# A change to a kernel

A Trainium2 kernel in raw Bass. Each change is traced through the code before it is run; then its result is given, and at the end why.

## The inputs

From the reference program:

~~~python
kernel_name = 'mk_cond_seq_d2_seqx_r8_b96f96'
~~~

The reference program's inputs, by name, type and shape:

~~~text
x: float32 [2, 512, 144]
cond_1152: float32 [2, 144]
L0_cond_ln1_w: float32 [144]
L0_cond_ln1_b: float32 [144]
L0_cond_wq: float32 [144, 144]
L0_cond_wk: float32 [144, 144]
L0_cond_wv: float32 [144, 144]
L0_cond_wo: float32 [144, 144]
L0_cond_wo_b: float32 [144]
L0_cond_ln2_w: float32 [144]
L0_cond_ln2_b: float32 [144]
L0_cond_fc1_w: float32 [144, 576]
L0_cond_fc1_b: float32 [576]
L0_cond_fc2_w: float32 [576, 144]
L0_cond_fc2_b: float32 [144]
L0_cond_ada_w: float32 [144, 864]
L0_cond_ada_b: float32 [864]
L1_cond_w_adaln: float32 [144, 864]
L1_cond_b_adaln: float32 [864]
L1_cond_w_qkv: float32 [144, 432]
L1_cond_b_qkv: float32 [432]
L1_cond_w_proj: float32 [144, 144]
L1_cond_b_proj: float32 [144]
L1_cond_w_gate: float32 [144, 4]
L1_cond_w1: float32 [4, 144, 576]
L1_cond_b1: float32 [4, 576]
L1_cond_w2: float32 [4, 576, 144]
L1_cond_b2: float32 [4, 144]
~~~

## The kernel

This version passes the check below. Parts that the changes do not touch are left out, as marked.

~~~python
import concourse.bass as bass
from concourse import mybir
from contextlib import ExitStack
fp32 = mybir.dt.float32
bf16 = mybir.dt.bfloat16
ALU = mybir.AluOpType
ACT = mybir.ActivationFunctionType
AX = mybir.AxisListType
P = 128
B, S, D = 2, 512, 144
T = S // P
C = B * T
NH, HD = 16, 9
G4 = 4
NHG = NH // G4
NPAIR = B * NH // 2
DT = D - P
NPART = 6
TR_ = NPART * DT
TB_ = TR_ + 3
HID = 4 * D
E = 4
# ... lines 23 to 32 left out
def two_blocks(nc, x, cond_t, consts, ada, rows, wqkv, w_tails, wo, w1, we_tails, w2, out):
    ctx = ExitStack()
    with ctx:
# ... lines 36 to 39 left out
        A_PROB, A_KT, A_QT, A_QK = 0, 16384, 16384 + 8192, 16384 + 8192 + 4096
# ... lines 41 to 52 left out
        hT = f32(o, C * P).rearrange("p (b s) -> p b s", b=B)
# ... lines 54 to 84 left out
        hm0 = f32(A_PROB, B * NM0 * S).rearrange("p (b m s) -> p b m s", b=B, m=NM0)
# ... lines 86 to 90 left out
        X = sb("X", [P, C, D])
        qkv = sb("qkv", [P, C, 3 * D])
        o_tok = sb("o_tok", [P, C, D])
# ... lines 94 to 99 left out
        w2g = sb("w2g", [P, B, NM0, D])
# ... lines 101 to 103 left out
        NC_ = (P, 4, 4, 4, NM0 + NM1, E)
        cst = sb("cst", [P, sum(NC_)])
        idf, cm, ct, pick, b1c, gate_m = [cst[:, sum(NC_[:n]):sum(NC_[:n + 1])] for n in range(6)]
# ... lines 107 to 113 left out
        ab_m = sb("ab_m", [P, 2, 2, 2, B])
        ab_t = sb("ab_t", [TR_, 2, 2, 2, B])
        st6 = sb("st6", [P, B, T, 6])
        mv = sb("mv", [P, B, T, 2])
        ln4 = sb("ln4", [P, 2, B, T])
# ... lines 119 to 132 left out
        oT = hT
        oTt = t_h
# ... lines 135 to 137 left out
        ps = ctx.enter_context(nc.psum_tensor("ps", [P, 8, 512], fp32))
        psb = [ps[:, n, :].bitcast(bf16) for n in range(8)]
        TRB, PVB = 7, 6
# ... lines 141 to 144 left out
        qkv_mm qkv_ev xb o_tr oT_ev oTt_ev proj_mm x_new fc1_mm gelu fc2_mm lg_mm route ln_tail gates_a bias2 moe_mm
        moe_acc fin""".split()
        s = {n: sem(n) for n in NAMES}
        AT = """st ex sm mx nstep tq tk evq evk pv oev ot ou on vs spv spa spp qz""".split()
# ... lines 149 to 157 left out
        def halves(eng, half, start):
# ... lines 159 to 163 left out
            for h in range(LOOP0 + LOOPN, NPAIR):
                half(0, h, True)
        def has(i, k, peeled, lo=0):
            return not peeled or lo <= 4 * i + k < NPAIR
        @block.sync
        def _(sp):
            sp.dma_start(X[:, 0:T, :], x[0:S, :].rearrange("(c p) d -> p c d", p=P)).then_inc(s["x_in0"], 16)
            sp.dma_start(ada_m[:, 0:NN], ada[0:P, 0:NN]).then_inc(s["ada1_in"], 16)
            sp.dma_start(ada_t[0:DT + 1, :], ada[P:D + 1, :]).then_inc(s["adat_in"], 16)
            sp.dma_start(cst[:, :], consts).then_inc(s["consts_in"], 16)
            sp.dma_start(X[:, T:C, :], x[S:B * S, :].rearrange("(c p) d -> p c d", p=P)).then_inc(s["x_in1"], 16)
            sp.dma_start(w_src[0:TB_, 0:3 * D], w_tails[:, 0:3 * D]).then_inc(s["wt_in"], 16)
            sp.dma_start(wq_m[:, :, :], wqkv.rearrange("l p f -> p l f")).then_inc(s["wq_in"], 16)
            sp.dma_start(ada_m[:, NN + NG:NA], ada[0:P, NN + NG:NA]).then_inc(s["adar_in"], 16)
            sp.dma_start(ada_g[:, 0:NG], ada[0:P, NN:NN + NG]).then_inc(s["adag_in"], 16)
            sp.dma_start(ada_g[0:DT + 1, NG:2 * NG], ada[P:D + 1, NN:NN + NG]).then_inc(s["adag_in"], 16)
            sp.dma_start(w_src[0:TB_, 3 * D:NW], w_tails[:, 3 * D:NW]).then_inc(s["wt2_in"], 16)
            sp.dma_start(w1d[:, :], w1[0:P, 0:HID]).then_inc(s["w1d_in"], 16)
            sp.dma_start(w2g[:, 1, 0:NM0 - 1, :], w2[0:(NM0 - 1) * P, :].rearrange("(m p) d -> p m d", p=P)).then_inc(s["w2d_in"], 16)
            sp.dma_start(w2g[0:64, 1, NM0 - 1, :], w2[(NM0 - 1) * P:HID, :]).then_inc(s["w2d_in"], 16)
# ... lines 184 to 186 left out
            sp.wait_ge(a[0]["on"], 16)
            sp.dma_start(e_src[0:TR_, :], we_tails).then_inc(s["et_in"], 16)
            sp.wait_ge(a[1]["tq"], NPAIR)
# ... lines 190 to 192 left out
            for c in range(C):
                sp.wait_ge(s["fin"], 2 * (c + 1))
                sp.dma_start(out[c * P:(c + 1) * P, :], X[:, c, :]).then_inc(s["out_done"], 16)
# ... lines 196 to 206 left out
        def _(pool):
            def rstd(n, b):
                pool.wait_ge(s["ln_ve"], 2 * n + b + 1)
                pool.tensor_tensor(ln4[:, 1, b, :], ln4[:, 0, b, :], minus_half[:, :], ALU.pow).then_inc(s["ln_y"], 1)
# ... lines 211 to 226 left out
            def fold_gates():
# ... lines 228 to 230 left out
                for b in range(B):
                    for l in range(2):
                        pool.tensor_tensor(wog_m[:, b, l, :], wog_m[:, 1, l, :], graw[:, 2 * l, b, :], ALU.mult).then_inc(s["gated"], 1)
                        pool.tensor_tensor(wog_t[:, b, l, :], wog_t[:, 1, l, :], graw[0:DT, 2 * l, b, :], ALU.mult).then_inc(s["gated"], 1)
                for b in range(B):
                    for n, sec in enumerate((0, 2, 1)):
                        pool.tensor_tensor(gbias[:, b, n, :], gbias[:, 1, n, :], graw[:, sec, b, :], ALU.mult).then_inc(s["gated"], 1)
                pool.wait_ge(s["gated"], 14)
            def fold_fc2():
                pool.wait_ge(s["w2d_in"], 32)
                for b in range(B):
                    for m in range(NM0):
                        r = P if m < NM0 - 1 else HID - P * (NM0 - 1)
                        pool.tensor_tensor(w2g[0:r, b, m, :], w2g[0:r, 1, m, :], graw[0:r, 1, b, :], ALU.mult).then_inc(s["gated"], 1)
            def add_bias(n):
                for c in range(C):
                    pool.tensor_tensor(X[:, c, :], X[:, c, :], gbias[:, c // T, n, :], ALU.add).then_inc(s["xb"], 1)
            for l in range(2):
# ... lines 249 to 254 left out
                def split_group(i, u, n):
                    at = 14 * n
                    for v4, r4, put, w in split_pool(pool, l, i, u):
# ... lines 258 to 262 left out
                        pool.tensor_tensor(r4, v4, put(p0[0]), ALU.subtract).then_inc(q["spp"], 1)
# ... lines 264 to 267 left out
                        pool.tensor_tensor(put(p2[0]), r4, put(p1[0]), ALU.subtract).then_inc(q["spp"], 1)
# ... lines 269 to 273 left out
                for u in range(B):
                    pool.wait_ge(s["qkv_ev"], 8 * l + 4 * u + 4)
# ... lines 276 to 281 left out
                pool.wait_ge(s["ln_z"], 32 * l + 16)
# ... lines 283 to 289 left out
                if l == 0:
                    pool.wait_ge(s["ln_ve"], 2 * l + 4)
                    pool.wait_ge(s["ln_y"], 4)
                    pool.memset(hR[TR_:TB_, :, :], 1.0).then_inc(s["ones_h"], 1)
                    pool.wait_ge(s["ones_h"], 1)
                    pool.memset(qk[:, 0].rearrange("p b t h c -> p (b t h) c")[:, :, MXC:MXC + 3], 0.0).then_inc(a[1]["qz"], 1)
                    pool.wait_ge(s["ln_z"], 32)
# ... lines 297 to 300 left out
        def _(act):
            act.dma_start(c_m[:, 0, :], cond_t[0:P, :]).then_inc(s["cond_in"], 16)
            act.dma_start(c_t[0:DT, 0, :], cond_t[P:D, :]).then_inc(s["cond_in"], 16)
            act.wait_ge(s["half_set"], 2)
            act.wait_ge(s["cond_in"], 32)
            act.activation(c_m[:, 1, :], c_m[:, 0, :], ACT.Exp, scale=-1.0).then_inc(s["silu_a"], 1)
            act.activation(c_t[0:DT, 1, :], c_t[0:DT, 0, :], ACT.Exp, scale=-1.0).then_inc(s["silu_a"], 1)
            def preload(func):
                act.activation(idle[:, 1:2], idle[:, 0:1], func).then_inc(s["table"], 1)
            def modulate(n, b):
                if n == 0:
                    act.wait_ge(s["mod_v"], 6)
# ... lines 313 to 326 stand in the diff
                q = a[l]
                modulate(2 * l, 0)
# ... lines 329 to 336 stand in the diff
                    for g in where[0][1:]:
                        act.activation(qk[:, kq, b, :, 0:G4, g * HD:(g + 1) * HD], v4, ACT.Copy).then_inc(q["spa"], 1)
                    act.wait_ge(q["spv"], 8 * b + 4 * kq + 2)
                    g = where[1][1]
                    act.activation(qk[:, kq, b, :, 0:G4, g * HD:(g + 1) * HD],
                                   spl[:, kq].rearrange("p t (h d) -> p t h d", h=G4), ACT.Copy).then_inc(q["spa"], 1)
                def projected(lo, hi):
                    for c in range(lo, hi):
                        act.wait_ge(s["qkv_mm"], 8 * l + c + 1)
                        act.activation(qkv[:, c, :], ps[:, QKV_BANK[c], 0:3 * D], ACT.Copy).then_inc(s["qkv_ev"], 1)
                def outputs_out(g):
                    act.wait_ge(q["pv"], 4 * g + 4)
                    if isinstance(g, int) and g >= 6:
                        act.wait_ge(q["ot"], g)
                    act.activation(oS[:, :], ps[:, output_bank(g), :], ACT.Copy).then_inc(q["oev"], 1)
                def half(i, k, peeled):
                    hg, b, pp = pos(i, k)
                    for j in range(T):
                        if has(i, k, peeled):
# ... lines 356 to 358 left out
                            act.activation(prob[:, b, 2 * pp:2 * pp + 2, j, :], ps[:, 2 * (j % 2):2 * (j % 2) + 2, :],
                                           ACT.Exp, scale=1.0 / 3.0).then_inc(q["ex"], 1)
                        if l == 0 and peeled and j == 0 and k in (0, 1, 2):
# ... lines 362 to 364 left out
                            to = (g_last[:, :, :].rearrange("p b d -> p (b d)") if n == 2 else
                                  we_tail[:, :].bitcast(fp32)[:, n * w:(n + 1) * w])
                            act.activation(to, ps[:, PVB, 0:w], ACT.Copy).then_inc(s["gates_a"], 1)
                        if j == 0 and k % 2 == 0 and (not peeled or 4 <= 4 * i + k):
                            outputs_out(2 * i + (k - 4) // 2)
                        if j == 0 and peeled and k == NPAIR - 1:
                            outputs_out(6)
                        if j == 0 and has(i, k + 3, peeled):
# ... lines 373 to 377 left out
                            for hh in range(2):
                                act.activation(kT[64 * hh:64 * hh + 64, b3, bass.ds(4 * hg3 + 2 * p3 + hh, 1), :],
                                               psb[TRB][64 * hh:64 * hh + 64, 0:S].rearrange("p (a s) -> p a s", a=1),
                                               ACT.Copy).then_inc(q["evk"], 1)
                            act.activation(qT[:, b3, bass.ds(2 * hg3 + p3, 1), :],
                                           psb[TRB][:, S:2 * S].rearrange("p (a s) -> p a s", a=1),
                                           ACT.Copy).then_inc(q["evk"], 1)
                if l == 1:
                    preload(ACT.Exp)
# ... lines 387 to 394 stand in the diff
                copies(1, 0, Q_PART)
# ... lines 396 to 407 stand in the diff
                    for n in range(B * NM0):
                        b, m = divmod(n, NM0)
                        r = P if m < NM0 - 1 else HID - P * (NM0 - 1)
                        act.wait_ge(s["fc1_mm"], n + 1)
                        act.activation(hm0[0:r, b, m, :], ps[0:r, 4 + n % 4, :], ACT.Gelu, bias=b1c[0:r, m:m + 1]).then_inc(s["gelu"], 1)
                        if n == NM0 - 1:
                            modulate(1, 1)
                else:
                    for n in range(B * NM1):
                        b, m = divmod(n, NM1)
                        if n == UP0:
                            modulate(3, 1)
# ... lines 420 to 423 left out
                        act.activation(hm1[b][:, m, :], ps[:, 4 + n % 4, :], ACT.Gelu_apprx_tanh,
                                       bias=b1c[:, NM0 + m:NM0 + m + 1]).then_inc(s["gelu"], 1)
        @block.vector
        def _(v):
            def parts_of_weights(src, ta, tb, tc, dst, name, at, rows=TR_):
                v.tensor_copy(ta, src).then_inc(s[name], 1)
                v.wait_ge(s[name], at + 1)
                v.scalar_tensor_tensor(tb, ta, pick[0:rows, 2:3], src, ALU.mult, ALU.add).then_inc(s[name], 1)
# ... lines 432 to 434 left out
                v.scalar_tensor_tensor(dst, tc, pick[0:rows, 3:4], tb, ALU.mult, ALU.add).then_inc(s[name], 1)
            def silu():
                v.wait_ge(s["silu_a"], 2)
                v.tensor_scalar(c_m[:, 2, :], c_m[:, 1, :], 1.0, None, ALU.add).then_inc(s["silu_v"], 1)
                v.tensor_scalar(c_t[0:DT, 2, :], c_t[0:DT, 1, :], 1.0, None, ALU.add).then_inc(s["silu_v"], 1)
                v.wait_ge(s["silu_v"], 2)
                v.reciprocal(c_m[:, 3, :], c_m[:, 2, :]).then_inc(s["silu_v"], 1)
                v.reciprocal(c_t[0:DT, 3, :], c_t[0:DT, 2, :]).then_inc(s["silu_v"], 1)
                v.wait_ge(s["silu_v"], 4)
                v.wait_ge(s["one_v"], 1)
                v.tensor_tensor(c_m[:, 4, :], c_m[:, 0, :], c_m[:, 3, :], ALU.mult).then_inc(s["silu_v"], 1)
                v.tensor_tensor(c_t[0:DT, 4, :], c_t[0:DT, 0, :], c_t[0:DT, 3, :], ALU.mult).then_inc(s["silu_v"], 1)
            def stats(n, b):
                for t in range(T):
                    if n == 0:
                        v.wait_ge(s[f"x_in{b}"], 16)
                    else:
                        v.wait_ge(s["x_new"], 8 * (n - 1) + b * T + t + 1)
                    v.bn_stats(st6[:, b, t, :], X[:, b * T + t, :]).then_inc(s["ln_stats"], 1)
                for t in range(T):
                    v.wait_ge(s["ln_stats"], 8 * n + 4 * b + t + 1)
                    v.bn_aggr(mv[:, b, t, :], st6[:, b, t, :]).then_inc(s["ln_aggr"], 1)
                v.wait_ge(s["ln_aggr"], 8 * n + 4 * b + 4)
                v.tensor_scalar(ln4[:, 0, b, :], mv[:, b, :, 1], EPS[n // 2], None, ALU.add).then_inc(s["ln_ve"], 1)
# ... lines 459 to 470 stand in the diff
                v.wait_ge(s["ln_tail"], 4 * n + 2 * b + 2)
                v.scalar_tensor_tensor(t_b[0:TR_, b, :], t_a[0:TR_, b, :], pick[0:TR_, 0:1], t_h[0:TR_, b, :],
                                       ALU.mult, ALU.add).then_inc(s["ln_r"], 1)
                v.wait_ge(s["ln_r"], at + 1)
                v.tensor_copy(t_c[0:TR_, b, :], t_b[0:TR_, b, :]).then_inc(s["ln_r"], 1)
                v.wait_ge(s["ln_r"], at + 2)
                v.scalar_tensor_tensor(hR[0:TR_, b, :], t_c[0:TR_, b, :], pick[0:TR_, 1:2], t_b[0:TR_, b, :],
# ... lines 478 to 484 stand in the diff
                for sc, ab, col, o, r in halves_:
                    v.tensor_scalar(ab[:, 0, n, 0, :], sc[:, n, :], col[0:r, 2 * n:2 * n + 1], None, ALU.mult).then_inc(s["mod_v"], 1)
                    v.scalar_tensor_tensor(ab[:, 0, n, 1, :], sc[:, n, :], col[0:r, 2 * n + 1:2 * n + 2],
# ... lines 488 to 494 stand in the diff
                cs, n = slice(lo, hi), hi - lo
                parts_of_weights(w_src[0:TB_, cs], w_a[0:TB_, 0:n], w_b[0:TB_, 0:n], w_c[0:TB_, 0:n], w_tail[0:TB_, cs], "wt_v", at, TB_)
            v.memset(c_t[0:DT + 1, 4, :], 1.0).then_inc(s["one_v"], 1)
            kz = kT.rearrange("p b (r two) s -> p (b r) two s", two=2)
# ... lines 499 to 513 stand in the diff
            for l in range(2):
# ... lines 515 to 523 stand in the diff
                    split_tails(0, 3 * D, NW)
                    v.wait_ge(s["silu_v"], 6)
                    v.tensor_copy(cb_m, c_m[:, 4, :].rearrange("p (b o) -> p b o", o=1).to_broadcast([P, B, P])).then_inc(s["cb_v"], 1)
                    v.tensor_copy(cb_t[0:DT + 1], c_t[:, 4, :].rearrange("p (b o) -> p b o", o=1).to_broadcast([DT + 1, B, P])).then_inc(s["cb_v"], 1)
                def first_group(b):
                    v.wait_ge(s["qkv_ev"], 8 * l + 4 * b + 4)
                    for kq, where in ((0, Q_PART), (1, K_PART)):
# ... lines 531 to 539 left out
                        v.tensor_tensor(r4, v4, put(where[0][0]), ALU.subtract).then_inc(q["spv"], 1)
# ... lines 541 to 543 left out
                        v.tensor_tensor(put(where[2][0]), r4, put(where[1][0]), ALU.subtract).then_inc(q["spv"], 1)
                def outputs_read(g):
                    v.wait_ge(q["ot"], g + 1)
                    if isinstance(g, int) and g >= 6:
                        v.wait_ge(q["on"], 2 * g)
                    v.tensor_copy(ou[:, :, :, :], ps[:, TRB, :].rearrange("p (t h c) -> p t h c", t=T, h=G4)[:, :, :, 0:1 + HD]).then_inc(q["ou"], 1)
                def over_sum(g):
                    v.wait_ge(q["ou"], g + 1)
                    v.reciprocal(rc[:, :, :], ou[:, :, :, 0]).then_inc(q["on"], 1)
                def scaled(g, hg, b):
                    v.wait_ge(q["on"], 2 * g + 1)
                    v.tensor_tensor(o_tok[:, b * T:(b + 1) * T, bass.ds(hg * (G4 * HD), G4 * HD)].rearrange("p t (h d) -> p t h d", h=G4),
                                    ou[:, :, :, 1:1 + HD],
                                    rc[:, :, :].rearrange("p t (h o) -> p t h o", o=1).to_broadcast([P, T, G4, HD]),
                                    ALU.mult).then_inc(q["on"], 1)
                def half(i, k, peeled):
# ... lines 560 to 565 left out
                    do_o = k % 2 == 1 and (not peeled or 5 <= n4 < NPAIR - 1)
# ... lines 567 to 569 left out
                    for n in range(8):
                        if has(i, k + 2, peeled):
                            v.wait_ge(q["sm"], 32 * i + 8 * (k + 2) + n + 1)
                            v.reduce_max(mx[:, k % 2, n // 2, n % 2:n % 2 + 1], ps[:, 4 + n % 2, :], AX.X).then_inc(q["mx"], 1)
# ... lines 574 to 579 left out
                        if do_q and n == 0:
                            v.wait_ge(q["mx"], 32 * i + 8 * (k + 1) + 8)
                            v.tensor_scalar(qm[:, :, :, MXC], m1, -1.0, None, ALU.mult).then_inc(q["nstep"], 1)
                        if do_q and n == 1:
                            v.wait_ge(q["nstep"], at + 1)
                            v.scalar_tensor_tensor(nmx[:, :, :], m1, -1.0, qm[:, :, :, MXC], ALU.mult, ALU.subtract).then_inc(q["nstep"], 1)
# ... lines 586 to 588 left out
                        if do_q and n == 3:
                            v.wait_ge(q["nstep"], at + 3)
                            v.tensor_tensor(qm[:, :, :, MXC + 2], nmx[:, :, :], qm[:, :, :, MXC + 1], ALU.subtract).then_inc(q["nstep"], 1)
# ... lines 592 to 595 left out
                    if peeled and n4 >= NPAIR - 2:
                        g = n4 - NPAIR + 7
                        outputs_read(g)
# ... lines 599 to 607 stand in the diff
                half(0, -2, True)
                def projected(b):
# ... lines 610 to 624 stand in the diff
                stats(n, 1)
                tails(n, 0)
                normalise(n, 1)
                if l == 1:
                    tails(3, 1)
                else:
                    def expert_tails(lo, hi):
                        for e in range(lo, hi):
                            cs = slice(e * HID, (e + 1) * HID)
                            if e:
                                v.wait_ge(s["et_v"], 4 * e)
                            parts_of_weights(e_src[0:TR_, cs], e_a[0:TR_], e_b[0:TR_], e_c[0:TR_], we_tail[0:TR_, cs], "et_v", 4 * e)
                    def mlp_out(lo, hi):
# ... lines 638 to 644 stand in the diff
                    mlp_out(0, 2)
                    tails(1, 1)
                    mlp_out(2, T)
                    stats(2, 0)
                    expert_tails(2, 3)
                    normalise(2, 0)
                    expert_tails(3, E)
                    tails(2, 0)
                    mlp_out(T, C)
                    stats(2, 1)
                    normalise(2, 1)
# ... lines 656 to 662 left out
            v.reduce_max(sm[:, 0, :], lg[:, :, :], AX.X).then_inc(s["moe_acc"], 1)
            v.wait_ge(s["moe_acc"], 1)
            v.tensor_tensor(lw[:, :, :], lg[:, :, :], sm[:, 0, :].rearrange("p (c o) -> p c o", o=1).to_broadcast([P, C, E]),
                            ALU.subtract).then_inc(s["route"], 1)
# ... lines 667 to 673 left out
            for e in range(E):
# ... lines 675 to 678 left out
                chain(v.tensor_tensor(big[:, 1, :, e, :], big[:, 1, :, e, :],
                                      below[:, e:e + 1, :].to_broadcast([P, C, E]), ALU.mult))
            chain(v.tensor_tensor(big[:, 2, :, :, :], big[:, 0, :, :, :], big[:, 1, :, :, :], ALU.add))
            chain(v.reduce_sum(cw[:, :, :], big[:, 2, :, :, :], AX.X))
            chain(v.tensor_scalar(cw[:, :, :], cw[:, :, :], 2.0, None, ALU.is_lt))
            v.wait_ge(s["route"], 3)
            chain(v.tensor_tensor(cw[:, :, :], cw[:, :, :], lw[:, :, :], ALU.mult))
            chain(v.reduce_sum(sm[:, 1, :], cw[:, :, :], AX.X))
            chain(v.reciprocal(sm[:, 2, :], sm[:, 1, :]))
            chain(v.tensor_tensor(cw[:, :, :], cw[:, :, :], sm[:, 2, :].rearrange("p (c o) -> p c o", o=1).to_broadcast([P, C, E]), ALU.mult))
            v.wait_ge(s["we_in"], 48)
            for e in range(E):
                for c in range(C):
                    if e == 0:
                        v.tensor_scalar(acc[:, c, :], b2_row[:, 0, :], cw[:, c, 0:1], None, ALU.mult).then_inc(s["bias2"], 1)
                    else:
                        v.wait_ge(s["bias2"], E + (e - 1) * C + c + 1)
                        v.scalar_tensor_tensor(acc[:, c, :], b2_row[:, e, :], cw[:, c, e:e + 1], acc[:, c, :],
                                               ALU.mult, ALU.add).then_inc(s["bias2"], 1)
            for c in range(C):
                v.wait_ge(s["bias2"], E + (E - 1) * C + c + 1)
                for e in range(E):
# ... lines 701 to 704 left out
                    v.scalar_tensor_tensor(acc[:, c, :], ps[:, e, 0:D],
                                           cw[:, c, e:e + 1], acc[:, c, :], ALU.mult, ALU.add).then_inc(s["moe_acc"], 1)
                v.wait_ge(s["moe_acc"], r + (c + 1) * E)
                v.tensor_tensor(acc[:, c, :], acc[:, c, :], g_last[:, c // T, :], ALU.mult).then_inc(s["fin"], 1)
                v.wait_ge(s["fin"], 2 * c + 1)
                v.tensor_tensor(X[:, c, :], acc[:, c, :], X[:, c, :], ALU.add).then_inc(s["fin"], 1)
        @block.tensor
# ... lines 712 to 718 stand in the diff
                    cs = slice(o + m * D, o + m * D + P)
                    mm(ps[:, bank, at:at + B], ada_m[:, cs], c_m[:, 4, :], start=True, stop=False)
                    mm(ps[:, bank, at:at + B], ada_t[0:DT + 1, cs], c_t[:, 4, :], start=False, stop=True)
                for m in range(2):
                    at = 16 + (4 * l + 2 * n + m) * B
                    cs = slice(o + 2 * D + m * TR_, o + 2 * D + (m + 1) * TR_)
                    mm(ps[0:TR_, bank, at:at + B], ada_m[:, cs], c_m[:, 4, :], start=True, stop=False)
                    last = mm(ps[0:TR_, bank, at:at + B], ada_t[0:DT + 1, cs], c_t[:, 4, :], start=False, stop=True)
                return last
# ... lines 728 to 730 left out
            columns(0, 0).then_inc(s["mod_mm"], 1)
            def gate_row(n):
# ... lines 733 to 735 left out
                to = ps[:, PVB, (n % 3) * D:(n % 3 + 1) * D]
                mm(to, cb_m[:, b, :], ada_g[:, g * D:(g + 1) * D], start=True, stop=False)
                mm(to, cb_t[0:DT + 1, b, :], ada_g[0:DT + 1, NG + g * D:NG + (g + 1) * D],
                   start=False, stop=True).then_inc(s["gate_mm"], 1)
            def transpose_z(n, b):
                pe.wait_ge(s["ln_z"], 16 * n + 8 * b + 4)
# ... lines 742 to 763 stand in the diff
                else:
                    pe.wait_ge(s["gelu"], B * NM0)
                    pe.wait_ge(s["ones_h"], 1)
                def project(lo, hi):
# ... lines 768 to 787 stand in the diff
                        return
                    if not (peeled and n3 == 0):
                        pe.wait_ge(q["evk"], 12 * i + 3 * (k + 3))
# ... lines 791 to 794 left out
                    if peeled and n3 < 4:
# ... lines 796 to 802 left out
                        pe.wait_ge(s["qkv_ev"], 8 * l + 4 * b3 + 4)
# ... lines 804 to 806 left out
                def ready_max(i, k, peeled):
                    if not has(i, k + 1, peeled):
                        return
                    pe.wait_ge(q["nstep"], 16 * i + 4 * (k + 1) + 4)
                    if peeled and k % 2 == 1 and k + 3 >= NPAIR:
# ... lines 812 to 822 stand in the diff
                    last.then_inc(q["ot"], 1)
                def head_outputs(m, g, u):
                    c, h0 = m // 2, (m % 2) * (S // 2)
                    bank = output_bank(g)
                    if m == 0:
# ... lines 828 to 832 left out
                        if bank != PVB:
                            pe.wait_ge(q["mx"], 8 * NPAIR)
                        elif not (isinstance(g, int) and g == 0):
                            pe.wait_ge(q["oev"], g)
                    if m % 2 == 0:
                        pe.wait_ge(q["ex"], 8 * g + 5 + c)
                    for h in range(G4):
                        last = mm(ps[32 * h:32 * h + 32, bank, h0:h0 + S // 2], vS[:, u, c, h, :],
                                  prob[:, u, h, c, h0:h0 + S // 2], start=(m == 0), stop=(c == T - 1),
                                  tile_position=(0, 32 * h), skip_group_check=True)
                    if m % 2:
                        last.then_inc(q["pv"], 1)
                def half(i, k, peeled):
# ... lines 846 to 851 left out
                    def score_for_max(j, hh):
# ... lines 853 to 855 left out
                        mm(ps[:, 4 + hh, :], qT[:, b2, bass.ds(2 * hg2 + p2, 1), j * P:(j + 1) * P],
                           kT[:, b2, bass.ds(4 * hg2 + 2 * p2 + hh, 1), :], start=True, stop=True).then_inc(q["sm"], 1)
                    kq_at = 3 if peeled and k == -1 else 0
                    def transposes_kq():
                        if has(i, k + 3, peeled):
                            if not has(i, k + 2, peeled):
                                ready_kq(i, k, peeled)
                            for w, kq in ((0, 1), (1, 0)):
                                for t in range(T):
                                    last = pe.transpose(psb[TRB][:, w * S + t * P:w * S + (t + 1) * P],
                                                        qk[:, kq, b3, t, bass.ds(4 * hg3 + 2 * p3, 2), :], idb[:, :])
                            last.then_inc(q["tk"], 1)
                    def scores_less_max(j):
                        if j == 0:
                            pe.wait_ge(q["evq"], n4 + 1)
                        if not (peeled and n4 == 0 and j < 2):
                            pe.wait_ge(q["ex"], 16 * i + 4 * k + j - 1)
                        for hh in range(2):
                            last = mm(ps[:, 2 * (j % 2) + hh, :],
                                      kT[:, b, bass.ds(4 * hg + 2 * pp + hh, 1), j * P:(j + 1) * P],
                                      qT[:, b, bass.ds(2 * hg + pp, 1), :], start=True, stop=True)
                        last.then_inc(q["st"], 1)
# ... lines 878 to 880 left out
                    for j in range(T):
                        if has(i, k + 2, peeled):
                            if j == 0:
                                pe.wait_ge(q["evk"], 12 * i + 3 * (k + 3))
                                if l == 0 and peeled and k == -2:
                                    pe.wait_ge(s["mod_v"], MODV)
# ... lines 887 to 901 left out
                        if peeled and k >= NPAIR - 2:
                            if j == 3 and k == NPAIR - 2:
                                outputs_to_tokens(5)
                            if j == 2 and k == NPAIR - 1:
# ... lines 906 to 911 stand in the diff
                            u = ((k - 2 - odd) // 2) % 2
                            for m in ((6, 7) if sl == 7 else (sl - 1,)):
# ... lines 914 to 916 left out
                        if j == 2 and has(i, k + 1, peeled):
                            if not has(i, k + 2, peeled):
                                ready_max(i, k, peeled)
                            for t in range(T):
                                last = pe.transpose(psb[TRB][:, t * P:(t + 1) * P],
                                                    qk[:, 0, b1, t, bass.ds(4 * hg1 + 2 * p1, 2), :], idb[:, :])
# ... lines 923 to 938 stand in the diff
                    for c in range(b * T, (b + 1) * T):
# ... lines 940 to 957 stand in the diff
                if l == 0:
# ... lines 959 to 965 stand in the diff
                            n = b * NM0 + m
                            r = P if m < NM0 - 1 else HID - P * (NM0 - 1)
# ... lines 968 to 987 stand in the diff
                    transpose_z(1, 1)
                    mlp_down(0)
                    mlp_up(1)
                    transpose_z(2, 0)
                    mlp_down(1)
                else:
                    pe.wait_ge(s["we_in"], 48)
                    pe.wait_ge(s["et_v"], 4 * E)
                    pe.wait_ge(s["x_new"], 24)
# ... lines 997 to 1006 stand in the diff
                        for c in range(C):
                            b, t = divmod(c, T)
                            mm(ps[:, 0, c * E:(c + 1) * E], hT[:, b, t * P:(t + 1) * P], gate_m[:, :], start=True, stop=False)
                            last = mm(ps[:, 0, c * E:(c + 1) * E], hR[0:TR_, b, t * P:(t + 1) * P],
                                      w_tail[0:TR_, 6 * D + HID:NW], start=False, stop=True)
                        last.then_inc(s["lg_mm"], 1)
                    def down(b):
                        for c in range(b * T, (b + 1) * T):
                            t = c % T
                            for e in range(E):
# ... lines 1017 to 1021 left out
                                while lo < hi:
# ... lines 1023 to 1025 left out
                                    last = mm(ps[:, e, 0:D],
                                              hm1[b][r0:r1, m, t * P:(t + 1) * P], w2e[r0:r1, m, :],
                                              start=(lo == e * HID), stop=(lo + r1 - r0 == hi))
                                    lo += r1 - r0
                                last.then_inc(s["moe_mm"], 1)
# ... lines 1031 to 1037 stand in the diff
                    up(1, 0, NM1)
# ... lines 1039 to 1044 stand in the diff
ROUTE = 1 + 3 * E + 7
_INS = ["x", "cond_t", "consts", "ada", "rows", "wqkv", "w_tails", "wo", "w1", "we_tails", "w2"]
def _lay_out(i):
# ... lines 1048 to 1061 left out
    part = np.repeat(np.arange(NPART), DT)
# ... lines 1063 to 1078 left out
    consts[0:TR_, P + 4:P + 8] = tail(ln)
# ... lines 1080 to 1083 left out
    bias = np.zeros((3, w_tails.shape[1]), np.float32)
    bias[:, 3 * D:6 * D] = f[L1 + "b_qkv"]
    return {
# ... lines 1087 to 1089 left out
        "w_tails": np.concatenate([w_tails, bias]),
# ... lines 1091 to 1109 left out
~~~

## The check

Each version is built for the chip and then run in the instruction-level simulator with its race detector on. The run must end, and the outputs must be finite and agree with the reference within bounds. A version can fail by a data race, a semaphore race, a deadlock, NaN or inf, wrong values, a read of memory that it has not written, or a refusal by the build. The simulator fills memory that was never written with NaN and refuses most reads of bytes that still belong to an earlier tile.

## Change 1, to the kernel above

~~~diff
--- before.py
+++ after.py
@@ -313,14 +313,14 @@
                 elif n == 1:
                     act.wait_ge(s["mod_v"], MODV)
                 act.wait_ge(s["ln_zt"], 4 * n + 2 * b + 1)
-                act.activation(hT[:, b, :], ps[:, b, :], ACT.Identity,
-                               scale=ab_m[:, n // 2, n % 2, 0, b:b + 1],
-                               bias=ab_m[:, n // 2, n % 2, 1, b:b + 1]).then_inc(s["ln_ht"], 1)
-                act.wait_ge(s["ln_zt"], 4 * n + 2 * b + 2)
                 for d in (t_a, t_h):
                     act.activation(d[0:TR_, b, :], ps[0:TR_, 2 + b, :], ACT.Identity,
                                    scale=ab_t[:, n // 2, n % 2, 0, b:b + 1],
                                    bias=ab_t[:, n // 2, n % 2, 1, b:b + 1]).then_inc(s["ln_tail"], 1)
+                act.wait_ge(s["ln_zt"], 4 * n + 2 * b + 2)
+                act.activation(hT[:, b, :], ps[:, b, :], ACT.Identity,
+                               scale=ab_m[:, n // 2, n % 2, 0, b:b + 1],
+                               bias=ab_m[:, n // 2, n % 2, 1, b:b + 1]).then_inc(s["ln_ht"], 1)
             act.wait_ge(s["wt_in"], 16)
             act.activation(w_a[0:TR_, 0:3 * D], w_src[0:TR_, 0:3 * D], ACT.Copy).then_inc(s["wt_p"], 1)
             for l in range(2):
@@ -329,8 +329,6 @@
                 if l == 0:
                     act.wait_ge(s["wt_p"], 2)
                     act.activation(w_c[0:TR_, 0:3 * D], w_b[0:TR_, 0:3 * D], ACT.Copy).then_inc(s["wt_p"], 1)
-                if l == 0:
-                    modulate(0, 1)
                 def copies(b, kq, where):
                     v4 = qkv[:, b * T:(b + 1) * T, kq * D:kq * D + G4 * HD].rearrange("p t (h d) -> p t h d", h=G4)
                     act.wait_ge(s["qkv_ev"], 8 * l + 4 * b + 4)
@@ -387,8 +385,7 @@
                 projected(0, T)
                 copies(0, 0, Q_PART)
                 copies(0, 1, K_PART)
-                if l == 1:
-                    modulate(2, 1)
+                modulate(2 * l, 1)
                 half(0, -3, True)
                 half(0, -2, True)
                 projected(T, C)
@@ -396,12 +393,13 @@
                 copies(1, 1, K_PART)
                 half(0, -1, True)
                 halves(act, half, 0)
-                outputs_out(7)
                 for b in range(B):
                     act.wait_ge(s["o_tr"], 4 * l + 2 * b + 1)
-                    act.activation(oT[:, b, :], ps[:, b, :], ACT.Copy).then_inc(s["oT_ev"], 1)
+                    act.activation(oT[:, b, :], ps[:, HEADS_BANK[b][0], :], ACT.Copy).then_inc(s["oT_ev"], 1)
+                    if b == 0:
+                        outputs_out(7)
                 act.wait_ge(s["o_tr"], 4 * l + 4)
-                act.activation(oTt[0:DT, 1, :], ps[0:DT, 3, :], ACT.Copy).then_inc(s["oTt_ev"], 1)
+                act.activation(oTt[0:DT, 1, :], ps[0:DT, HEADS_BANK[1][1], :], ACT.Copy).then_inc(s["oTt_ev"], 1)
                 preload(ACT.Gelu if l == 0 else ACT.Gelu_apprx_tanh)
                 modulate(2 * l + 1, 0)
                 if l == 0:
@@ -459,12 +457,12 @@
             def normalise(n, b):
                 v.wait_ge(s["ln_y"], 2 * n + b + 1)
                 for t in range(T):
-                    v.tensor_scalar(z[:, b, t, 0:P], X[:, b * T + t, 0:P], mv[:, b, t, 0:1], ln4[:, 1, b, t:t + 1],
-                                    ALU.subtract, ALU.mult).then_inc(s["ln_z"], 1)
-                for t in range(T):
                     v.tensor_scalar(z[:, b, t, P:P + TR_].rearrange("p (g d) -> p g d", g=NPART),
                                     X[:, b * T + t, P:D].rearrange("p (g d) -> p g d", g=1).to_broadcast([P, NPART, DT]),
                                     mv[:, b, t, 0:1], ln4[:, 1, b, t:t + 1],
+                                    ALU.subtract, ALU.mult).then_inc(s["ln_z"], 1)
+                for t in range(T):
+                    v.tensor_scalar(z[:, b, t, 0:P], X[:, b * T + t, 0:P], mv[:, b, t, 0:1], ln4[:, 1, b, t:t + 1],
                                     ALU.subtract, ALU.mult).then_inc(s["ln_z"], 1)
             def tails(n, b):
                 at = 6 * n + 3 * b
@@ -478,7 +476,7 @@
                                        ALU.mult, ALU.add).then_inc(s["ln_r"], 1)
             def modulation0(n, at):
                 halves_ = ((sc1_m, ab_m, cm, 0, P), (sc1_t, ab_t, ct, 16, TR_))
-                bank = 4 if n == 0 else 7
+                bank = 4
                 for sc, ab, col, o, r in halves_:
                     v.tensor_scalar(sc[:, n, :], ps[0:r, bank, o + (2 * n + 1) * B:o + (2 * n + 2) * B], 1.0, None, ALU.add).then_inc(s["mod_v"], 1)
                 v.wait_ge(s["mod_v"], at + 2)
@@ -488,7 +486,7 @@
                                            ps[0:r, bank, o + 2 * n * B:o + (2 * n + 1) * B], ALU.mult, ALU.add).then_inc(s["mod_v"], 1)
             def modulation1():
                 for ab, o, r in ((ab_m, 0, P), (ab_t, 16, TR_)):
-                    cols = ps[0:r, 4, o + 4 * B:o + 8 * B].rearrange("p (n m b) -> p n m b", n=2, m=2)
+                    cols = ps[0:r, 5, o + 4 * B:o + 8 * B].rearrange("p (n m b) -> p n m b", n=2, m=2)
                     v.tensor_scalar(ab[:, 1, :, 0, :], cols[:, :, 1, :], 1.0, None, ALU.add).then_inc(s["mod_v"], 1)
                     v.tensor_copy(ab[:, 1, :, 1, :], cols[:, :, 0, :]).then_inc(s["mod_v"], 1)
             def split_tails(at, lo, hi):
@@ -499,15 +497,14 @@
             v.memset(kz[0:64, :, 1, :].bitcast(fp32), 0.0).then_inc(s["kt_zero"], 1)
             silu()
             stats(0, 0)
-            stats(0, 1)
-            normalise(0, 0)
             v.wait_ge(s["mod_mm"], 1)
             v.wait_ge(s["consts_in"], 16)
             modulation0(0, 0)
+            normalise(0, 0)
             v.wait_ge(s["wt_p"], 1)
             v.scalar_tensor_tensor(w_b[0:TR_, 0:3 * D], w_a[0:TR_, 0:3 * D], pick[0:TR_, 2:3],
                                    w_src[0:TR_, 0:3 * D], ALU.mult, ALU.add).then_inc(s["wt_p"], 1)
-            normalise(0, 1)
+            stats(0, 1)
             v.wait_ge(s["wt_p"], 3)
             v.scalar_tensor_tensor(w_tail[0:TR_, 0:3 * D], w_c[0:TR_, 0:3 * D], pick[0:TR_, 3:4],
                                    w_b[0:TR_, 0:3 * D], ALU.mult, ALU.add).then_inc(s["wt_p"], 1)
@@ -515,9 +512,7 @@
                 q = a[l]
                 if l == 0:
                     tails(0, 0)
-                    tails(0, 1)
-                    v.wait_ge(s["mod_mm"], 2)
-                    modulation0(1, 6)
+                    normalise(0, 1)
                     v.tensor_copy(idb[:, :], idf[:, :]).then_inc(s["id_b"], 1)
                     v.wait_ge(s["wt_p"], 4)
                     v.wait_ge(s["wt2_in"], 16)
@@ -599,9 +594,11 @@
                         over_sum(g)
                         scaled(g, g // 2, g % 2)
                 first_group(0)
-                if l == 1:
-                    tails(2, 1)
-                else:
+                if l == 0:
+                    v.wait_ge(s["mod_mm"], 2)
+                    modulation0(1, 6)
+                tails(2 * l, 1)
+                if l == 0:
                     v.wait_ge(s["mod_mm"], 3)
                     modulation1()
                 half(0, -3, True)
@@ -610,15 +607,15 @@
                     for c in range(b * T, (b + 1) * T):
                         v.wait_ge(s["proj_mm"], 8 * l + c + 1)
                         v.wait_ge(s["xb"], 16 * l + c + 1)
-                        v.tensor_tensor(X[:, c, :], ps[:, 4 + 2 * b + c % 2, 0:D], X[:, c, :], ALU.add).then_inc(s["x_new"], 1)
+                        v.tensor_tensor(X[:, c, :], ps[:, PROJ_BANK[c], 0:D], X[:, c, :], ALU.add).then_inc(s["x_new"], 1)
                 halves(v, half, -1)
                 v.wait_ge(s["o_tr"], 4 * l + 2)
-                v.tensor_copy(oTt[0:DT, 0, :], ps[0:DT, 2, :]).then_inc(s["oTt_ev"], 1)
+                v.tensor_copy(oTt[0:DT, 0, :], ps[0:DT, HEADS_BANK[0][1], :]).then_inc(s["oTt_ev"], 1)
+                n = 2 * l + 1
+                projected(0)
                 outputs_read(7)
                 over_sum(7)
                 scaled(7, 3, 1)
-                n = 2 * l + 1
-                projected(0)
                 stats(n, 0)
                 projected(1)
                 normalise(n, 0)
@@ -638,7 +635,7 @@
                         for c in range(lo, hi):
                             v.wait_ge(s["fc2_mm"], c + 1)
                             v.wait_ge(s["xb"], 8 + c + 1)
-                            v.tensor_tensor(X[:, c, :], ps[:, c // T + 2 * (c % 2), 0:D], X[:, c, :], ALU.add).then_inc(s["x_new"], 1)
+                            v.tensor_tensor(X[:, c, :], ps[:, FC2_BANK[c], 0:D], X[:, c, :], ALU.add).then_inc(s["x_new"], 1)
                     v.wait_ge(s["et_in"], 16)
                     v.wait_ge(s["gated"], GATED)
                     expert_tails(0, 2)
@@ -712,7 +709,7 @@
         def _(pe):
             mm = nc.tensor.matmul
             def columns(l, n):
-                bank = (4, 7, 4, 4)[2 * l + n]
+                bank = 4 + l
                 o = 0 if (l, n) == (0, 0) else NG + (2 * l + n) * NN
                 for m in range(2):
                     at = (4 * l + 2 * n + m) * B
@@ -742,22 +739,20 @@
                 if n == 0:
                     pe.wait_ge(s["consts_in"], 16)
                 for t in range(T):
-                    last = pe.transpose(ps[:, b, t * P:(t + 1) * P], z[:, b, t, 0:P], idf[:, :])
+                    last = pe.transpose(ps[0:TR_, 2 + b, t * P:(t + 1) * P], z[:, b, t, P:P + TR_], idf[:, :])
                 last.then_inc(s["ln_zt"], 1)
                 pe.wait_ge(s["ln_z"], 16 * n + 8 * b + 8)
                 for t in range(T):
-                    last = pe.transpose(ps[0:TR_, 2 + b, t * P:(t + 1) * P], z[:, b, t, P:P + TR_], idf[:, :])
+                    last = pe.transpose(ps[:, b, t * P:(t + 1) * P], z[:, b, t, 0:P], idf[:, :])
                 last.then_inc(s["ln_zt"], 1)
-            def normed(n, b):
+            def normed_main(n, b):
                 pe.wait_ge(s["ln_ht"], 2 * n + b + 1)
+            def normed_tail(n, b):
                 pe.wait_ge(s["ln_r"], 3 * (2 * n + b + 1))
             for l in range(2):
                 q = a[l]
                 if l == 0:
                     transpose_z(0, 0)
-                    transpose_z(0, 1)
-                    pe.wait_ge(s["adar_in"], 16)
-                    columns(0, 1).then_inc(s["mod_mm"], 1)
                     pe.wait_ge(s["wq_in"], 16)
                     pe.wait_ge(s["wt_p"], 4)
                     pe.wait_ge(s["mod_v"], 6)
@@ -768,20 +763,21 @@
                     kr = TB_ if l else TR_
                     for c in range(lo, hi):
                         b, t = divmod(c, T)
-                        normed(2 * l, b)
-                        if l == 0 and c == 3:
-                            pe.wait_ge(s["mod_v"], 12)
+                        normed_main(2 * l, b)
+                        if l == 1 and c == 2:
+                            pe.wait_ge(s["x_new"], 16)
                         to = ps[:, QKV_BANK[c], 0:3 * D]
                         mm(to, hT[:, b, t * P:(t + 1) * P], wq_m[:, l, :], start=True, stop=False)
+                        normed_tail(2 * l, b)
                         mm(to, hR[0:kr, b, t * P:(t + 1) * P],
                            w_tail[0:kr, 3 * D * l:3 * D * (l + 1)], start=False, stop=True).then_inc(s["qkv_mm"], 1)
                 project(0, T)
+                transpose_z(2 * l, 1)
                 if l == 0:
-                    pe.wait_ge(s["qkv_ev"], 1)
+                    pe.wait_ge(s["adar_in"], 16)
+                    pe.wait_ge(s["qkv_ev"], 2)
+                    columns(0, 1).then_inc(s["mod_mm"], 1)
                     columns(1, 0)
-                    columns(1, 1).then_inc(s["mod_mm"], 1)
-                else:
-                    transpose_z(2, 1)
                 def ready_kq(i, k, peeled):
                     n3 = 4 * i + k + 3
                     if not has(i, k + 3, peeled):
@@ -812,11 +808,25 @@
                         pe.wait_ge(q["ou"], (k - 3) // 2)
                     n = 12 * i + 3 * (k + 4)
                     pe.wait_ge(q["evk"], (6 if k == -1 else min(n, 3 * NPAIR)) if peeled else n)
+                def transpose_heads(b):
+                    pe.wait_ge(q["on"], 14 + 2 * b)
+                    if b == 0:
+                        pe.wait_ge(q["oev"], 7)
+                    else:
+                        pe.wait_ge(q["ex"], 4 * NPAIR)
+                    for t in range(T):
+                        last = pe.transpose(ps[:, HEADS_BANK[b][0], t * P:(t + 1) * P], o_tok[:, b * T + t, 0:P], idf[:, :])
+                    last.then_inc(s["o_tr"], 1)
+                    for t in range(T):
+                        last = pe.transpose(ps[0:DT, HEADS_BANK[b][1], t * P:(t + 1) * P], o_tok[:, b * T + t, P:D], idf[:, :])
+                    last.then_inc(s["o_tr"], 1)
                 def outputs_to_tokens(g):
                     last_ = isinstance(g, int) and g >= 5
                     pe.wait_ge(q["evq"], NPAIR if last_ else 2 * g + 6)
                     if last_:
                         pe.wait_ge(q["ou"], g)
+                    if last_ and g == 7:
+                        pe.wait_ge(s["oTt_ev"], 2 * l + 1)
                     pe.wait_ge(q["oev"], g + 1)
                     for t in range(T):
                         last = pe.transpose(ps[:, TRB, t * P:(t + 1) * P], oS[:, t * P:(t + 1) * P], idf[:, :])
@@ -906,6 +916,8 @@
                                 outputs_to_tokens(6)
                             for m in LAST_PIECES[k - NPAIR + 2][j]:
                                 head_outputs(m, k - NPAIR + 8, k % 2)
+                            if j == 3 and k == NPAIR - 1:
+                                transpose_heads(0)
                         elif 4 * odd + j and (not peeled or n4 >= 2 + odd):
                             sl = 4 * odd + j
                             g = 2 * i + (k - 2 - odd) // 2
@@ -923,16 +935,6 @@
                             last.then_inc(q["tq"], 1)
                         if j == 3 and not odd and (not peeled or 4 <= n4 < NPAIR - 2):
                             outputs_to_tokens(2 * i + (k - 4) // 2)
-                def transpose_heads(b):
-                    if b == 0:
-                        pe.wait_ge(q["ex"], 4 * NPAIR)
-                    pe.wait_ge(q["on"], 14 + 2 * b)
-                    for t in range(T):
-                        last = pe.transpose(ps[:, b, t * P:(t + 1) * P], o_tok[:, b * T + t, 0:P], idf[:, :])
-                    last.then_inc(s["o_tr"], 1)
-                    for t in range(T):
-                        last = pe.transpose(ps[0:DT, 2 + b, t * P:(t + 1) * P], o_tok[:, b * T + t, P:D], idf[:, :])
-                    last.then_inc(s["o_tr"], 1)
                 def project_heads(b):
                     pe.wait_ge(s["oT_ev"], 2 * l + b + 1)
                     pe.wait_ge(s["oTt_ev"], 2 * l + b + 1)
@@ -940,18 +942,19 @@
                         t = c % T
                         if t >= 2:
                             pe.wait_ge(s["x_new"], 16 * l + c - 1)
-                        to = ps[:, 4 + 2 * b + c % 2, 0:D]
+                        to = ps[:, PROJ_BANK[c], 0:D]
                         mm(to, oT[:, b, t * P:(t + 1) * P], wog_m[:, b, l, :], start=True, stop=False)
                         mm(to, oTt[0:DT, b, t * P:(t + 1) * P], wog_t[:, b, l, :],
                            start=False, stop=True).then_inc(s["proj_mm"], 1)
                 half(0, -3, True)
+                if l == 0:
+                    columns(1, 1).then_inc(s["mod_mm"], 1)
                 halves(pe, half, -2)
                 head_outputs(6, 7, 1)
                 head_outputs(7, 7, 1)
-                transpose_heads(0)
-                outputs_to_tokens(7)
                 pe.wait_ge(s["gated"], 8)
                 project_heads(0)
+                outputs_to_tokens(7)
                 transpose_heads(1)
                 project_heads(1)
                 transpose_z(2 * l + 1, 0)
@@ -959,7 +962,7 @@
                     pe.wait_ge(s["w1d_in"], 16)
                     pe.wait_ge(s["wt_v"], 4)
                     def mlp_up(b):
-                        normed(1, b)
+                        normed_main(1, b)
                         if b == 0:
                             pe.wait_ge(s["x_new"], 8)
                         for m in range(NM0):
@@ -968,20 +971,22 @@
                             if n >= 4:
                                 pe.wait_ge(s["gelu"], n - 3)
                             mm(ps[0:r, 4 + n % 4, :], w1d[:, m * P:m * P + r], hT[:, b, :], start=True, stop=False)
+                            normed_tail(1, b)
                             mm(ps[0:r, 4 + n % 4, :], w_tail[0:TR_, 6 * D + m * P:6 * D + m * P + r], hR[0:TR_, b, :],
                                start=False, stop=True).then_inc(s["fc1_mm"], 1)
                     def mlp_down(b):
                         pe.wait_ge(s["gated"], GATED)
-                        normed(1, b)
                         for c in range(b * T, (b + 1) * T):
                             t = c % T
-                            if t >= 2:
+                            if b == 0 and t >= 2:
                                 pe.wait_ge(s["x_new"], 8 + c - 1)
                             for m in range(NM0):
                                 r = P if m < NM0 - 1 else HID - P * (NM0 - 1)
                                 if t == 0:
                                     pe.wait_ge(s["gelu"], NM0 * b + m + 1)
-                                last = mm(ps[:, b + 2 * (c % 2), 0:D], hm0[0:r, b, m, t * P:(t + 1) * P], w2g[0:r, b, m, :],
+                                    if b == 0:
+                                        normed_tail(1, 0)
+                                last = mm(ps[:, FC2_BANK[c], 0:D], hm0[0:r, b, m, t * P:(t + 1) * P], w2g[0:r, b, m, :],
                                           start=(m == 0), stop=(m == NM0 - 1))
                             last.then_inc(s["fc2_mm"], 1)
                     mlp_up(0)
@@ -997,10 +1002,11 @@
                     def up(b, lo, hi):
                         for m in range(lo, hi):
                             n = b * NM1 + m
-                            normed(3, b)
+                            normed_main(3, b)
                             if n >= 4:
                                 pe.wait_ge(s["gelu"], B * NM0 + n - 3)
                             mm(ps[:, 4 + n % 4, :], w1e[:, m * P:(m + 1) * P], hT[:, b, :], start=True, stop=False)
+                            normed_tail(3, b)
                             mm(ps[:, 4 + n % 4, :], we_tail[0:TR_, m * P:(m + 1) * P], hR[0:TR_, b, :],
                                start=False, stop=True).then_inc(s["fc1_mm"], 1)
                     def gate_logits():
@@ -1031,7 +1037,8 @@
                     up(0, 0, 2)
                     transpose_z(3, 1)
                     up(0, 2, UP0 + 4)
-                    normed(3, 1)
+                    normed_main(3, 1)
+                    normed_tail(3, 1)
                     gate_logits()
                     up(0, UP0 + 4, NM1)
                     down(0)
@@ -1039,6 +1046,9 @@
                     down(1)
 GATED = 8 + 6 + 2 * NM0
 UP0 = 2
+FC2_BANK = (0, 2, 0, 2, 1, 3, 6, 7)
+HEADS_BANK = ((6, 7), (1, 3))
+PROJ_BANK = (4, 6, 4, 6, 5, 7, 5, 7)
 QKV_BANK = (4, 5, 6, 7, 0, 1, 2, 3)
 LAST_PIECES = (((), (0, 1), (2, 3, 4), (5, 6, 7)), ((), (0, 1), (2, 3), (4, 5)))
 MODV = 16
~~~

### Trace

1. Hunks in order.
- `modulate`: tail rows (`t_a`, `t_h`) first, then `hT`.
- ACT: `modulate(0, 1)` moves behind `copies(0, 1, K_PART)`; `outputs_out(7)` goes behind the first `oT` copy; head banks come from `HEADS_BANK`.
- `normalise`: tail columns first.
- `modulation0` uses bank 4, `modulation1` bank 5.
- Vector start-up: `modulation0(0, 0)` and `stats(0, 1)` move; `normalise(0, 1)` follows `tails(0, 0)`; `modulation0(1, 6)` and `tails(0, 1)` follow `first_group(0)`.
- `projected` uses `PROJ_BANK`, and `projected(0)` precedes `outputs_read(7)`; `mlp_out` uses `FC2_BANK`.
- PE: `columns` uses bank `4 + l`; `transpose_z` does tails first; `normed` splits; `transpose_z(0, 1)` follows `project(0, T)`; `columns(1, 1)` follows `half(0, -3)`.
- `transpose_heads(0)` moves into half 15; `project_heads(0)` precedes `outputs_to_tokens(7)`.

2. Do the `ln_z` and `ln_zt` counts match the swapped contents? For (n,b) = (0,0), `normalise` makes increments 1–4 with columns P to P+96 and 5–8 with 0 to P. PE waits 4 and transposes the tail into bank 2, then waits 8 and transposes the main part into bank 0. ACT waits `ln_zt` 1 and reads `ps[0:TR_, 2 + b, :]`, then waits 2 and reads bank 0. For (3,1): `ln_z` 60 and 64, `ln_zt` 15 and 16. All three engines swapped together.

3. Start-up progress. Vector waits `mod_mm` 1, from `columns(0, 0)`, issued before PE's loop. `modulation0(0, 0)` brings `mod_v` to 2 + 4 = 6. `normalise(0, 0)` lets PE transpose and ACT modulate. The wait for `wt_p` 1 is met by the activation before ACT's loop; `wt_p` 3 follows `modulate(0, 0)`, which needs nothing later on Vector. `tails(0, 0)` and `normalise(0, 1)` follow. PE runs `project(0, T)` before `transpose_z(0, 1)`, and it needs only b=0 data and `wt_p` 4. No cycle.

4. Can the new `modulate(0, 1)` position block anything? ACT first evacuates c=0..3 and makes its copies. Vector's `first_group(0)` waits `qkv_ev` 4, then `mod_mm` 2. PE, after `transpose_z(0, 1)`, waits `qkv_ev` 2 and runs `columns(0, 1)`. Then `tails(0, 1)` meets ACT's `modulate(0, 1)`. `mod_mm` 3 comes after `half(0, -3)`, whose split waits are fed by `first_group(0)`, already run.

5. Banks 4 and 5. `QKV_BANK` puts c=0 in 4 and c=1 in 5. The column matmuls wait `qkv_ev` 2, so ACT has read both. `modulation0(1, 6)` reads bank 4 while PE may write `columns(1, 0)` in bank 5: separate banks. `modulation1` waits `mod_mm` 3, after the last write of bank 5. `score_for_max` then overwrites 4 and 5 behind `pe.wait_ge(s["mod_v"], MODV)`; 6 + 6 + 4 = 16. The `mod_v` 12 wait removed from c=3 protected bank 7, which no longer holds columns.

6. Second half of the projection, banks 0..3. c=4 writes bank 0, whose reader is covered by `ln_ht` 1. c=5 writes bank 1 after `normed_main(0, 1)`, `ln_ht` 2. By then c=4's `normed_tail` has waited `ln_r` 6, which implies ACT read banks 2 and 3. Starting a group before the tail wait touches only its own output bank. The chain closes.

7. FC2. c=0..3 go to 0, 2, 0, 2 with `x_new` 9 and 10 before reuse. `transpose_z(2, 0)` rewrites 0 and 2 only after `stats(2, 0)` waited `x_new` 12. c=4 and 5 use 1 and 3, freed through `mlp_up(1)`'s normed waits. c=6 and 7 use 6 and 7: c=4 waited `gelu` up to 10, so ACT has finished there. Four distinct banks make the dropped waits for b=1 unnecessary. At l=1, c=0,1 use 4 and 5 after `gelu` 10; c=2 needs bank 6, and `pe.wait_ge(s["x_new"], 16)` covers 6 and 7.

8. Does that `x_new` 16 wait deadlock? Vector reaches `mlp_out(T, C)` after `tails(2, 0)`, which needs `modulate(2, 0)`, which ACT runs after ten gelus; `mlp_down(1)` is ahead of the wait on PE. No.

9. `transpose_heads(0)` in half 15, j=3. It waits `on` 14: groups 0..6, so all of b=0, are scaled. Group 6's chain: `head_outputs` at k=14, ACT's `outputs_out(6)` at k=15 j=0, PE's `outputs_to_tokens(6)` at j=2, Vector's g=6 in its half 15. All lie ahead of the wait. Bank 7 was read by `outputs_read(6)`, implied by `on` 14; bank 6 is covered by `oev` 7.

10. Group 7 is still accumulating then. In which bank? `output_bank` is not printed. Its branch `if bank != PVB` waits `mx` 8*NPAIR, which is what frees the maxima banks 4 and 5, so some late group uses one of those. Bank 6 or 4 for group 7 would clash with the head transposes or with `PROJ_BANK` c=0; bank 5 would not. No printed line decides it, so no fault can rest on it.

11. After the halves: `project_heads(0)` uses 4, 6, 4, 6. Bank 6 was read by ACT (`oT_ev` 2l+1); reuse at c=2,3 waits `x_new` 16l+1 and 16l+2. `outputs_to_tokens(7)` overwrites bank 7, read by Vector's `oTt` copy; the added wait `oTt_ev` 2l+1 covers it. Can ACT's increment meet it instead? That one needs `o_tr` 4l+4, made only later by PE, so no ambiguity.

12. Vector runs `projected(0)` before `outputs_read(7)`, and PE `project_heads(0)` before `outputs_to_tokens(7)`; ACT's first `oT` copy precedes `outputs_out(7)`. The orders agree. `transpose_heads(1)` waits `on` 16 and `ex` 64, freeing banks 1 and 3 from scores. Then c=4..7 use 5, 7, 5, 7: bank 5 after `oev` 8, bank 7 after `outputs_read(7)`.

13. Overlays. `oT` is `hT` and `oTt` is `t_h`. `modulate(2l+1, b)` rewrites slice b only after `x_new` for that b, so `proj_mm` has consumed it. `z` for (0,1) now lives alongside the split copies and `split_tails`; the copies already overlapped `z` at l=1, while the scratch placement is in left-out lines.

14. Weighing: every count and printed bank reuse closes. The riskiest new access is `project_heads(0)` and `transpose_heads(0)` writing 4, 6 and 7 while group 7 is not yet known to be evacuated; for `transpose_heads(0)`, `pe.wait_ge(q["oev"], 7)` and the wait for `on` 14 close banks 6 and 7 against earlier readers, while group 7's own bank is unseen. A bank race there would be the likeliest failure. The forecast is a pass.

Verdict before the run: it passes the check (chance of passing: 77 in 100).

### Result

The version passed the check.

## Why change 1 passed

A near version failed with a data race:

~~~text
PsumBankConflict: PSUM bank conflict (core 0): DVE READ(ps) and the earlier PE WRITE(ps) both use PSUM bank 4, partitions 0-31, and nothing orders them: the earlier instruction is PE instruction #61 and engine DVE is only synchronized with PE instructions through #48.
Prior Instruction I-3820 :  PE Matmult out=[dt.float32@ps_set+2076:[[4096, 96], [1, 2]]] in=[dt.float32@c_m_set+8:[[10, 128], [1, 2]], dt.float32@arena_set+2304:[[36864, 128], [1, 96]]] start_tensor_calc=True stop_tensor_calc=False tile_size=(128, 128) tile_position=(0, 0) 
[cut]
~~~

From that version to this one:

~~~diff
--- before.py
+++ after.py
@@ -487,5 +487,5 @@
             def modulation1():
                 for ab, o, r in ((ab_m, 0, P), (ab_t, 16, TR_)):
-                    cols = ps[0:r, 4, o + 4 * B:o + 8 * B].rearrange("p (n m b) -> p n m b", n=2, m=2)
+                    cols = ps[0:r, 5, o + 4 * B:o + 8 * B].rearrange("p (n m b) -> p n m b", n=2, m=2)
                     v.tensor_scalar(ab[:, 1, :, 0, :], cols[:, :, 1, :], 1.0, None, ALU.add).then_inc(s["mod_v"], 1)
                     v.tensor_copy(ab[:, 1, :, 1, :], cols[:, :, 0, :]).then_inc(s["mod_v"], 1)
@@ -710,5 +710,5 @@
             mm = nc.tensor.matmul
             def columns(l, n):
-                bank = 4
+                bank = 4 + l
                 o = 0 if (l, n) == (0, 0) else NG + (2 * l + n) * NN
                 for m in range(2):
@@ -776,7 +776,7 @@
                 if l == 0:
                     pe.wait_ge(s["adar_in"], 16)
-                    pe.wait_ge(s["qkv_ev"], 1)
-                    columns(0, 1)
-                    columns(1, 0).then_inc(s["mod_mm"], 1)
+                    pe.wait_ge(s["qkv_ev"], 2)
+                    columns(0, 1).then_inc(s["mod_mm"], 1)
+                    columns(1, 0)
                 def ready_kq(i, k, peeled):
                     n3 = 4 * i + k + 3
~~~

The easiest break was the second and fourth sets of modulation columns. Vector's `modulation0(1, 6)` waits `mod_mm` 2, while PE runs on to `columns(1, 1)` after `half(0, -3, True)` with no wait for that read.

Here `bank = 4 + l` puts both l=1 sets in bank 5, and `modulation1` reads bank 5 after `mod_mm` 3, the last column write there. Of the column sets, bank 4 takes only the two of l=0, and the later one, `columns(0, 1)`, carries `mod_mm` 2. Starting bank 5 needs c=1 evacuated, hence `pe.wait_ge(s["qkv_ev"], 2)`.

The near version kept `bank = 4` for all. The message's offset 2076 is 2048 + 28, and 28 = 16 + 6·2 is the first tail column set of `columns(1, 1)`. Counting from #48 as the end of `columns(1, 0)`, the 8 transposes in `half(0, -3, True)` and 5 matmuls reach #61. The message does not name the reader, but it is very likely `modulation0(1, 6)`, since `modulation1` waits for that write.

Its columns 4–7 and 20–23 are disjoint from 28–29. The deciding rule is per bank and quadrant: the message reports bank 4, partitions 0-31, and the Trainium skill's PSUM page says disjoint columns still collide.

The trace in hindsight. Step 5 decided it: it separates the bank 4 read from PE's bank 5 writes and puts `modulation1` behind `mod_mm` 3. It names only `columns(1, 0)` as the concurrent write, but its bank argument covers `columns(1, 1)`, the write in the near version's message.

Step 3 is false in "it needs only b=0 data and `wt_p` 4": PE also waits `wq_in` 16 and `mod_v` 6 there. Both are met, so no cycle arises.

Step 10 rested on the unprinted `output_bank` and step 13 partly on left-out lines. The simulator's pass settles step 10's doubt about a bank race there, not the chip.

To carry over. When a later group of matmuls is moved past a semaphore increment with no wait for the read that this increment releases, check that the reader does not share a PSUM bank and quadrant with the later group, even at different columns.
